# A change to a kernel

A Trainium2 kernel in raw Bass. Each change is traced through the code before it is run; then its result is given, and at the end why.

## The inputs

The reference program's inputs, by name, type and shape:

~~~text
x: float32 [8, 512, 1024]
ctx_2048: float32 [8, 512, 1024]
g_xattn: float32 [1]
g_ffn: float32 [1]
L0_xattn_time_decay: float32 [1024]
L0_xattn_time_first: float32 [1024]
L0_ffn_conv_w: float32 [1024, 2]
L0_ffn_Wq: float32 [1024, 512]
L0_ffn_Wk: float32 [1024, 512]
L0_ffn_Wv: float32 [1024, 1024]
L0_ffn_Wg: float32 [1024, 1024]
L0_ffn_router_w: float32 [16, 64, 2]
L0_ffn_Wout: float32 [1024, 1024]
~~~

## The kernel

This version passes the check below. Parts that the changes do not touch are left out, as marked.

~~~python
from contextlib import ExitStack
import concourse.bass as bass
from concourse import mybir
F32 = mybir.dt.float32
F16 = mybir.dt.float16
BF16 = mybir.dt.bfloat16
ALU = mybir.AluOpType
ACT = mybir.ActivationFunctionType
AX_X = mybir.AxisListType.X
AMAX = bass.bass_isa.ReduceOp.max
P = 128
NB = 8
TT = P // NB
SEG = TT + 1
C = 1024
KC = C // P
SQ = 32
CB = C // SQ
BB = SQ // TT
HALF = C // 2
H = 16
DK = 32
DV = 64
HG = 4
NG = H // HG
EPS = 1e-5
SHIFT = 40.0
U_MAX = 87.0
TINY = 1e-30
LN_BOUND = float(C) ** 0.5
HEAD_BOUND = float(DV) ** 0.5
W_TOP = 2.0 ** 14
H_TOP = 2.0 ** 15
G_TOP = 2.0 ** 14
UNITS = ("q", "k", "v0", "v1", "g0", "g1", "o0", "o1")
UQ, UK, UV, UG, UO = 0, 1, 2, 4, 6
def flamingo_layer(nc, x, ctxt, g_xattn, g_ffn, decay_cols, first_cols, conv_cols, w_q, w_k, w_v, w_g,
                   router, w_out, identity, causal, cos_rows, sin_rows, count_rows, head_rows, out):
    T = x.shape[1]
    N = T // TT
    LOOPED = (N - 3) // 3 * 3
    w_src = [w_q, w_k, w_v[:, 0:HALF], w_v[:, HALF:C], w_g[:, 0:HALF], w_g[:, HALF:C],
             w_out[:, 0:HALF], w_out[:, HALF:C]]
    with ExitStack() as ctx:
        def sb(name, shape, dt=F32):
            return ctx.enter_context(nc.sbuf_tensor(name, shape, dt))
        def bank(name):
            return ctx.enter_context(nc.psum_tensor(name, [P, HALF], F32))
        def sem(name):
            return ctx.enter_context(nc.semaphore(name))
        w_hi = sb("w_hi", [P, len(UNITS), KC, HALF], F16)
        w_lo = sb("w_lo", [P, len(UNITS), KC, HALF], F16)
        x_ring = sb("x_ring", [P, 3, C])
# ... lines 54 to 56 left out
        seg = sb("seg", [P, CB * BB * SEG])
        fa = sb("fa", [P, C])
        fb = sb("fb", [P, C])
        h_hi = sb("h_hi", [P, C], F16)
        h_lo = sb("h_lo", [P, C], F16)
# ... lines 62 to 84 left out
        def col(n):
            at[0] += n
            return small[:, at[0] - n:at[0]]
        dk = col(CB)
        eu = col(CB)
        cw0, cw1 = col(KC), col(KC)
        mx = col(len(UNITS) + 1)
        sw = col(len(UNITS) + 1)
        inv = col(len(UNITS))
# ... lines 94 to 108 left out
        ctmp = col(H)
        osum = col(H)
        ossq = col(H)
        ftmp = col(H)
        fac = col(H)
        gmx = col(1)
        grc = col(1)
        gsc = col(1)
        usc = col(2)
        carry_b = sb("carry_b", [P, CB * BB])
        carry_a = sb("carry_a", [P, CB * BB])
        ps_t = (bank("ps_t0"), bank("ps_t1"))
        ps_g = (bank("ps_g0"), bank("ps_g1"))
        ps_s = (bank("ps_s0"), bank("ps_s1"))
        ps_o = (bank("ps_o0"), bank("ps_o1"))
        s_const, s_w = sem("const_loaded"), [sem(f"weight_loaded{n}") for n in range(4)]
        s_x, s_vl, s_store = sem("x_loaded"), sem("v_loaded"), sem("out_stored")
        s_max, s_wsum, s_wall, s_wsc, s_whi, s_wlo = (sem(n) for n in
            ("max_done", "wsum_done", "wbound_all", "wscale_done", "whi_done", "wlo_done"))
        s_router, s_base = sem("router_loaded"), sem("base_done")
        s_ca, s_cv, s_cp = sem("const_act"), sem("const_dve"), sem("const_pool")
        s_xnp = sem("xn_transposed")
        s_ekt, s_evt, s_yt = sem("ek_transposed"), sem("ev_transposed"), sem("y_transposed")
        s_qp, s_kp, s_vp, s_gp, s_up = sem("q_proj"), sem("k_proj"), sem("v_proj"), sem("g_proj"), sem("out_proj")
        s_qtp, s_ktp, s_gtp = sem("q_transposed"), sem("k_transposed"), sem("gated_transposed")
        s_cump, s_sp, s_op = sem("cum_matmul"), sem("scores_matmul"), sem("o_matmul")
        s_bn1, s_ag1, s_rs1, s_nb1, s_e, s_ev = (sem(n) for n in
            ("bn1", "aggr1", "rstd1", "nbias1", "ek_done", "ev_done"))
        s_fda, s_fdb = sem("first_den"), sem("first_num")
        s_sca, s_scb, s_sva, s_svb = sem("scan_den"), sem("scan_num"), sem("save_den"), sem("save_num")
        s_den, s_num, s_rec, s_y, s_x2 = (sem(n) for n in
            ("den_done", "num_done", "recip_done", "y_done", "x2_done"))
        s_bn2, s_ag2, s_rs2, s_nb2, s_xn = (sem(n) for n in
            ("bn2", "aggr2", "rstd2", "nbias2", "xn_done"))
        s_z, s_z2, s_pre, s_h, s_hhi, s_hlo = (sem(n) for n in
# ... lines 144 to 161 left out
        flat = "p u k n -> p (u k n)"
        stage = (w_hi[:, UO:UO + 2, :, :].rearrange(flat).bitcast(F32),
                 w_lo[:, UO:UO + 2, :, :].rearrange(flat).bitcast(F32), work[:, 0, :], work[:, 1, :])
        def wait_lo(eng, u):
            eng.wait_ge(s_wlo, u + 1)
        def unit(w, u):
            return w[:, u, :, :].rearrange("p k n -> p (k n)")
        seg_rows = seg[:, :].rearrange("p (s t) -> p s t", t=SEG)
        def cbt(ap):
            return ap.rearrange("p (c b t) -> p c b t", c=CB, b=BB)
        def per_chunk(cols, lo, hi, n):
            return cols[:, lo:hi].rearrange("p (c o) -> p c o", o=1).to_broadcast([P, hi - lo, n])
        def per_head(cols, lo, hi, n):
            return cols[:, lo:hi].rearrange("p (h o) -> p h o", o=1).to_broadcast([P, hi - lo, n])
        def by_head(ap, d):
            return ap.rearrange("p (h d) -> p h d", d=d)
        def after(eng, s, value):
            if not isinstance(value, int) or value > 0:
                eng.wait_ge(s, value)
        def pipeline(eng, step):
            step(0, 0, True, True, True, False)
            with eng.Fori(1, LOOPED + 1, 3) as i:
                for r in range(3):
                    step(i + r, (1 + r) % 3, True, True, True, True)
            for i in range(LOOPED + 1, N - 2):
                step(i, i % 3, True, True, True, True)
            step(N - 2, (N - 2) % 3, True, True, False, True)
            step(N - 1, (N - 1) % 3, True, False, False, True)
            step(N, N % 3, False, False, False, True)
        def rotate(eng, E, i, half_of_tmp, src, dst, parts, done):
            scratch = tmp[:, half_of_tmp * HALF:(half_of_tmp + 1) * HALF]
# ... lines 193 to 202 left out
            eng.wait_ge(parts, 3 * (i + 1))
            E.tensor_tensor(dst, dst, scratch, ALU.add).then_inc(done, 1)
        @block.sync
        def _(sp):
            def load_x(j, slot):
                sp.dma_start(x_ring[:, slot, :], x[:, bass.ds(j * TT, TT), :]).then_inc(s_x, 16)
            def load_v(j):
                sp.dma_start(vx[:, :], ctxt[:, bass.ds(j * TT, TT), :]).then_inc(s_vl, 16)
            def load_unit(u):
                if u >= 4:
                    sp.wait_ge(s_whi, u - 3)
                    wait_lo(sp, u - 4)
                sp.dma_start(stage[u % 4].rearrange("p (k n) -> p k n", k=KC),
                             w_src[u].rearrange("(k p) n -> p k n", p=P)).then_inc(s_w[u % 4], 16)
            load_x(0, 0)
            load_v(0)
            for dst, src in ((dk, decay_cols), (eu, first_cols), (cw0, conv_cols[0]), (cw1, conv_cols[1]),
                             (ident[:, :], identity), (tg[:, 0:1], g_xattn.to_broadcast([P, 1])),
                             (tg[:, 1:2], g_ffn.to_broadcast([P, 1]))):
                sp.dma_start(dst, src).then_inc(s_const, 16)
            load_unit(0)
            load_unit(1)
            sp.wait_ge(s_x, 16)
            load_x(1, 1)
            load_unit(2)
            load_unit(3)
            for dst, src in ((causal_m[:, :], causal), (cos2[:, :], cos_rows), (sin2[:, :], sin_rows),
                             (cnt_c[:, :], count_rows), (head_m[:, :], head_rows),
                             (router_d[:, :], router[0:1, :].to_broadcast([P, C])),
                             (x_ring[:, 2, :], router[1:2, :].to_broadcast([P, C]))):
                sp.dma_start(dst, src).then_inc(s_router, 16)
            load_unit(4)
            load_unit(5)
            sp.wait_ge(s_xnp, 2)
            load_v(1)
            load_unit(6)
            load_unit(7)
            sp.wait_ge(s_base, 1)
            def step(i, slot, main, nxt, nxt2, prev):
                if prev:
                    after(sp, s_fin, 2 * i)
                    sp.dma_start(out[:, bass.ds((i - 1) * TT, TT), :], x_ring[:, (slot + 2) % 3, :])\
                      .then_inc(s_store, 16)
                if nxt2:
                    after(sp, s_store, 16 * i)
                    load_x(i + 2, (slot + 2) % 3)
                    after(sp, s_xnp, 2 * (i + 2))
                    load_v(i + 2)
            pipeline(sp, step)
            sp.wait_ge(s_store, 16 * N)
        @block.tensor
        def _(pe):
            def transposes(dst, src, s):
                for n in range(4):
                    last = nc.tensor.transpose(dst[:, n * P:(n + 1) * P], src[:, n * P:(n + 1) * P], ident[:, :])
                last.then_inc(s, 1)
            def project(dst, a_hi, a_lo, u, s, part=None):
                for kc in range(KC) if part is None else range(part * KC // 2, (part + 1) * KC // 2):
                    hi, lo = (a[:, kc * P:(kc + 1) * P] for a in (a_hi, a_lo))
                    nc.tensor.matmul(dst[:, :], hi, w_hi[:, u, kc, :], start=(kc == 0), stop=False)
                    nc.tensor.matmul(dst[:, :], hi, w_lo[:, u, kc, :], start=False, stop=False)
                    last = nc.tensor.matmul(dst[:, :], lo, w_hi[:, u, kc, :], start=False, stop=(kc == KC - 1))
                if part != 0:
                    last.then_inc(s, 1)
            def unit_ready(i, u):
                if isinstance(i, int) and i == 0:
                    pe.wait_ge(s_whi, u + 1)
                    wait_lo(pe, u)
            def step(i, slot, main, nxt, nxt2, prev):
                n, p = i + 1, i - 1
                if main:
# ... lines 274 to 314 left out
                if main and prev:
                    sign_sums(i)
                if nxt and not main:
                    xn_transposes(n, p, main, prev)
                if main:
                    for g in range(2):
# ... lines 321 to 325 left out
                        for part in range(2):
# ... lines 327 to 333 left out
                            elif (g, part) != (1, 1):
                                if (g, part) == (0, 1) and not prev:
                                    scores(i, 0)
                                    scores(i, 1)
                                if (g, part) == (0, 1) and nxt:
                                    xn_transposes(n, p, main, prev)
                                values(i, g)
# ... lines 341 to 343 left out
            def sign_sums(i):
                after(pe, s_sgn, i + 1)
                after(pe, s_p, 4 * i)
                nc.tensor.matmul(ps_s[0][:, 0:H], causal_m[:, :], sgn, start=True, stop=True).then_inc(s_cump, 1)
            def xn_transposes(n, p, main, prev):
                for g in range(2):
                    after(pe, s_xn, 2 * n + g + 1)
                    if main:
                        after(pe, (s_qt, s_kt)[g], n)
                    transposes(ps_t[g], vx[:, g * HALF:(g + 1) * HALF], s_xnp)
            def scores(i, g):
                after(pe, s_qb, 4 * i + g + 1)
                after(pe, s_kt, i + 1)
                after(pe, s_p, 4 * i + g - 1)
                if g == 0:
                    after(pe, s_cum, i + 1)
                nc.tensor.matmul(ps_s[g % 2][:, :], k_sb[:, g * P:(g + 1) * P], q_blk[g % 2],
                                 start=True, stop=True).then_inc(s_sp, 1)
            def values(i, g):
                after(pe, s_p, 4 * i + g + 1)
                after(pe, s_sv, i + 1)
                after(pe, s_o, 4 * i + g - 1)
                if g < 2:
                    after(pe, s_gtlo, 2 * i)
                for h in range(HG):
                    last = nc.tensor.matmul(ps_o[g % 2][:, h * P:(h + 1) * P], probs[g % 2][:, h * P:(h + 1) * P],
                                            v2[:, g * HG + h, :, :].rearrange("p s d -> p (s d)"),
                                            start=True, stop=True)
                last.then_inc(s_op, 1)
            pe.wait_ge(s_const, 16 * 7)
            step(-1, 2, False, True, True, False)
            pipeline(pe, step)
        @block.scalar
        def _(act):
            A = nc.scalar.activation
            act.wait_ge(s_const, 16 * 7)
            A(dk, dk, ACT.Exp).then_inc(s_ca, 1)
            act.wait_ge(s_ca, 1)
            A(dk, dk, ACT.Exp, scale=-1.0).then_inc(s_ca, 1)
            act.wait_ge(s_cv, 9)
            A(eu, eu, ACT.Exp).then_inc(s_ca, 1)
            A(tg, tg, ACT.Tanh).then_inc(s_ca, 1)
            A(delta[:, 0:KC], cw0, ACT.Abs).then_inc(s_ca, 1)
            A(sgn[:, 0:KC], cw1, ACT.Abs).then_inc(s_ca, 1)
            def bound_unit(u):
                act.wait_ge(s_w[u % 4], 16 * (u // 4 + 1))
                if u >= UO:
                    wait_lo(act, UG)
                A(unit(w_hi, u).bitcast(BF16), stage[u % 4], ACT.Abs, accum_out=mx[:, u:u + 1]).then_inc(s_wsum, 1)
            def split_unit(u):
                act.wait_ge(s_wsc, u + 1)
                A(unit(w_hi, u), stage[u % 4], ACT.Copy, scale=sw[:, u:u + 1]).then_inc(s_whi, 1)
            def exp_k(j, slot):
                act.wait_ge(s_nb1, j + 1)
                after(act, s_ekt, 2 * j)
                after(act, s_ev, j)
                for g in range(2):
                    part = slice(g * HALF, (g + 1) * HALF)
                    A(ek[:, part], x_ring[:, slot, part], ACT.Exp, scale=rs1, bias=nb1).then_inc(s_e, 1)
            def step(i, slot, main, nxt, nxt2, prev):
                n, p = i + 1, i - 1
                if prev:
                    after(act, s_oc, p + 1)
                    after(act, s_sp, 4 * (p + 1))
                    A(squares, o_sb, ACT.Square).then_inc(s_sq, 1)
                if main:
                    if isinstance(i, int) and i == 0:
                        wait_lo(act, UO)
                        wait_lo(act, UO + 1)
                    act.wait_ge(s_qp, i + 1)
                    after(act, s_qb, 4 * i)
                    A(q_sb, ps_g[0][:, :], ACT.Silu, scale=inv[:, UQ:UQ + 1]).then_inc(s_q, 1)
                    act.wait_ge(s_kp, i + 1)
                    after(act, s_sp, 4 * i)
                    A(k_sb, ps_g[1][:, :], ACT.Copy, scale=inv[:, UK:UK + 1]).then_inc(s_k, 1)
                if main:
                    copy_v(i, 0)
                    act.wait_ge(s_qtp, i + 1)
                    A(q_sb, ps_t[0][:, :], ACT.Copy).then_inc(s_qt, 1)
                    act.wait_ge(s_ktp, i + 1)
                    A(k_sb, ps_t[1][:, :], ACT.Copy).then_inc(s_kt, 1)
                if prev:
                    for g in range(2):
                        act.wait_ge(s_gtp, 2 * p + g + 1)
                        act.wait_ge(s_ss, p + 1)
                        A(gt_hi[:, g * HALF:(g + 1) * HALF], ps_o[g][:, :], ACT.Copy).then_inc(s_gthi, 1)
                if main:
                    copy_v(i, 1)
                    act.wait_ge(s_dl, 2 * (i + 1))
                    after(act, s_cf, i)
                    A(pr, delta, ACT.Abs).then_inc(s_th, 1)
                    act.wait_ge(s_th, 2 * i + 1)
                    A(pr, pr, ACT.Tanh, scale=0.5).then_inc(s_th, 1)
                if main:
                    q_block(i, 0)
                    q_block(i, 1)
                if nxt:
                    normed_x(n, (slot + 1) % 3)
                if main:
                    q_block(i, 2)
                    q_block(i, 3)
                    silu_gate(i, 0)
                if nxt:
                    silu_h(n)
                    split_h(n, 0)
                if main:
                    silu_gate(i, 1)
                if nxt:
                    split_h(n, 1)
                if nxt2:
                    exp_k(i + 2, (slot + 2) % 3)
            def normed_x(n, slot):
                act.wait_ge(s_nb2, n + 1)
                act.wait_ge(s_evt, 2 * (n + 1))
                for g in range(2):
                    part = slice(g * HALF, (g + 1) * HALF)
                    A(vx[:, part], x_ring[:, slot, part], ACT.Identity, scale=rs2, bias=nb2).then_inc(s_xn, 1)
            def silu_h(n):
                act.wait_ge(s_pre, n + 1)
                A(fa[:, :], fa[:, :], ACT.Silu).then_inc(s_h, 1)
            def split_h(n, g):
                act.wait_ge(s_h, n + 1)
                after(act, s_gp, 2 * n)
                A(h_hi[:, g * HALF:(g + 1) * HALF], fa[:, g * HALF:(g + 1) * HALF], ACT.Copy,
                  scale=sw[:, len(UNITS):len(UNITS) + 1]).then_inc(s_hhi, 1)
            def q_block(i, g):
                after(act, s_sp, 4 * i + g - 1)
                if g < 2:
                    after(act, s_up, 2 * i)
                act.wait_ge(s_qt, i + 1)
                for h in range(HG):
                    last = A(q_blk[g % 2][:, h * P:(h + 1) * P], q_sb[:, g * P:(g + 1) * P], ACT.Copy,
                             scale=head_m[:, h:h + 1])
                last.then_inc(s_qb, 1)
            def silu_gate(i, g):
                act.wait_ge(s_gp, 2 * i + g + 1)
                after(act, s_og, i)
                after(act, s_gm, i)
                A(sg[:, g * HALF:(g + 1) * HALF], ps_g[g][:, :], ACT.Silu,
                  scale=inv[:, UG + g:UG + g + 1]).then_inc(s_sg, 1)
            def copy_v(i, g):
                act.wait_ge(s_vp, 2 * i + g + 1)
                after(act, s_op, 4 * i)
                A(v2[:, g * 8:(g + 1) * 8, 0, :], by_head(ps_g[g][:, :], DV), ACT.Copy,
                  scale=inv[:, UV + g:UV + g + 1]).then_inc(s_vc, 1)
            exp_k(0, 0)
            bound_unit(0)
            bound_unit(1)
            split_unit(0)
            bound_unit(2)
            split_unit(1)
            bound_unit(3)
            split_unit(2)
            normed_x(0, 0)
            bound_unit(4)
            split_unit(3)
            silu_h(0)
            split_h(0, 0)
            split_h(0, 1)
            split_unit(4)
            bound_unit(5)
            split_unit(5)
            exp_k(1, 1)
            bound_unit(6)
            split_unit(6)
            split_unit(7)
            pipeline(act, step)
        @block.vector
        def _(dve):
            V = nc.vector
            U = len(UNITS)
            def scale_of(u, top, count):
                dve.wait_ge(s_wall, count)
                V.tensor_scalar(mx[:, u:u + 1], mx[:, u:u + 1], TINY, None, ALU.max).then_inc(s_sm, 1)
                dve.wait_ge(s_sm, 3 * count - 2)
                V.reciprocal(sw[:, u:u + 1], mx[:, u:u + 1]).then_inc(s_sm, 1)
                dve.wait_ge(s_sm, 3 * count - 1)
                V.tensor_scalar(sw[:, u:u + 1], sw[:, u:u + 1], top, None, ALU.mult).then_inc(s_sm, 1)
                dve.wait_ge(s_sm, 3 * count)
            def set_scale(u):
                scale_of(u, W_TOP, u + 2)
                V.tensor_scalar(inv[:, u:u + 1], mx[:, u:u + 1], mx[:, U:U + 1],
                                LN_BOUND / (W_TOP * H_TOP), ALU.mult, ALU.mult).then_inc(s_wsc, 1)
            def lo_unit(u):
                dve.wait_ge(s_whi, u + 1)
                if u >= UO:
                    wait_lo(dve, UG + 1)
                V.scalar_tensor_tensor(unit(w_lo, u), stage[u % 4], sw[:, u:u + 1], unit(w_hi, u),
                                       ALU.mult, ALU.subtract).then_inc(s_wlo, 1)
            def norm_stats(j, src, st, mv, s_bn, s_ag):
                after(dve, s_ag, j)
                for g in range(2):
                    last = V.bn_stats(st[:, 6 * g:6 * g + 6], src[:, g * HALF:(g + 1) * HALF])
                last.then_inc(s_bn, 1)
                dve.wait_ge(s_cv, 8)
                dve.wait_ge(s_bn, j + 1)
                V.bn_aggr(mv, st).then_inc(s_ag, 1)
            def recurrence_terms(n, src, carry, saved, turned, dst, first):
                after(dve, saved, n)
                V.tensor_copy(seg_rows[:, :, 0], carry[:, :]).then_inc(turned, 1)
                V.transpose(seg_rows[:, :, 1:SEG], src).then_inc(turned, 1)
                dve.wait_ge(turned, 2 * (n + 1))
                V.tensor_tensor(cbt(dst), seg_rows[:, :, 1:SEG].rearrange("p (c b) t -> p c b t", b=BB),
                                eu.rearrange("p (c o q) -> p c o q", o=1, q=1).to_broadcast([P, CB, BB, TT]),
                                ALU.mult).then_inc(first, 1)
            def scan(n, first, scanned, carry, saved):
                dve.wait_ge(first, n + 1)
                V.tensor_tensor_scan(seg[:, :], decay[:, :], seg[:, :], 0.0, ALU.mult, ALU.add).then_inc(scanned, 1)
                dve.wait_ge(scanned, n + 1)
                V.tensor_copy(carry[:, :], seg_rows[:, :, TT]).then_inc(saved, 1)
                if isinstance(n, int) and n == 0:
                    V.tensor_copy(seg_rows[:, :, 0], seg_rows[:, :, 1]).then_inc(s_y0, 1)
                    dve.wait_ge(s_y0, 1 if carry is carry_b else 2)
            def add_state(dst, done):
                rows = dst.rearrange("p (s t) -> p s t", t=TT)
                V.tensor_tensor(rows, rows, seg_rows[:, :, 0:TT], ALU.add).then_inc(done, 1)
            def step(i, slot, main, nxt, nxt2, prev):
                n, p = i + 1, i - 1
                o_h = by_head(o_sb, DV)
                if prev:
                    dve.wait_ge(s_o, 4 * (p + 1))
                    after(dve, s_oc, p)
                    V.tensor_reduce(osum, o_h, AX_X, ALU.add).then_inc(s_os, 1)
                    dve.wait_ge(s_os, p + 1)
                    V.tensor_scalar(osum, osum, 1.0 / DV, None, ALU.mult).then_inc(s_os2, 1)
                    dve.wait_ge(s_os2, p + 1)
                    V.tensor_tensor(o_h, o_h, per_head(osum, 0, H, DV), ALU.subtract).then_inc(s_oc, 1)
                if nxt:
                    denominator_terms(n)
                if prev:
                    dve.wait_ge(s_sq, p + 1)
                    V.tensor_reduce(ossq, by_head(squares, DV), AX_X, ALU.add).then_inc(s_ss, 1)
                if nxt:
                    denominator_scan(n)
                if prev:
# ... lines 579 to 584 left out
                if prev:
                    dve.wait_ge(s_f, p + 1)
                    dve.wait_ge(s_og, p + 1)
                    V.tensor_tensor(o_h, o_h, per_head(fac, 0, H, DV), ALU.mult).then_inc(s_gt, 1)
                if nxt:
                    numerator(n)
                if prev:
                    for g in range(2):
                        dve.wait_ge(s_gthi, 2 * p + g + 1)
                        part = slice(g * HALF, (g + 1) * HALF)
                        V.tensor_tensor(gt_lo[:, part], ps_o[g][:, :], gt_hi[:, part], ALU.subtract)\
                         .then_inc(s_gtlo, 1)
                if nxt:
                    recurrence_output(n, 0)
                if nxt:
                    recurrence_output(n, 1)
                if main:
                    for g in range(2):
                        dve.wait_ge(s_vr, 2 * i + g + 1)
                        V.tensor_reduce(delta[:, g * 8:(g + 1) * 8], by_head(tmp[:, g * HALF:(g + 1) * HALF], DV),
                                        AX_X, ALU.add).then_inc(s_dl, 1)
                    dve.wait_ge(s_dl, 2 * (i + 1))
                    after(dve, s_sv, i)
                    V.tensor_scalar(sgn, delta, 0.0, 2.0, ALU.is_ge, ALU.mult).then_inc(s_ob, 1)
                    dve.wait_ge(s_ob, 5 * i + 1)
                    V.tensor_scalar(sgn, sgn, -1.0, None, ALU.add).then_inc(s_sgn, 1)
                if prev:
                    dve.wait_ge(s_us, p + 1)
                    final(p, 0, (slot + 2) % 3)
                if nxt:
                    residual(n, (slot + 1) % 3)
                if main:
                    dve.wait_ge(s_cump, i + 1)
                    after(dve, s_cf, i)
                    V.tensor_tensor(ctmp, ps_s[0][:, 0:H], sgn, ALU.mult).then_inc(s_cum, 1)
                    dve.wait_ge(s_cum, i + 1)
                    V.tensor_scalar(ctmp, ctmp, cnt_c[:, :], None, ALU.add).then_inc(s_pr, 1)
                    dve.wait_ge(s_pr, 3 * i + 1)
                    V.reciprocal(ctmp, ctmp).then_inc(s_pr, 1)
                    dve.wait_ge(s_th, 2 * (i + 1))
                    V.tensor_scalar(pr, pr, 0.5 * DK ** -0.5, 0.5 * DK ** -0.5, ALU.mult, ALU.add).then_inc(s_pr, 1)
                    dve.wait_ge(s_pr, 3 * (i + 1))
                    V.tensor_tensor(coef, pr, ctmp, ALU.mult).then_inc(s_cf, 1)
                if prev:
                    final(p, 1, (slot + 2) % 3)
                if main:
                    mask(i, 0)
                    mask(i, 1)
                if nxt:
                    conv_products(n, 0)
                    conv_products(n, 1)
                if nxt:
                    conv_sum(n)
                if main:
# ... lines 639 to 642 left out
                if nxt2:
                    first_norm(i + 2, (slot + 2) % 3)
                if nxt:
                    h_low(n)
                if main:
                    head_out(i, 2)
                    head_out(i, 3)
            def final(p, g, slot):
                part = slice(g * HALF, (g + 1) * HALF)
                dve.wait_ge(s_up, 2 * p + g + 1)
                V.scalar_tensor_tensor(x_ring[:, slot, part], ps_g[g][:, :], usc[:, g:g + 1], x_ring[:, slot, part],
                                       ALU.mult, ALU.add).then_inc(s_fin, 1)
            def denominator_terms(n):
                dve.wait_ge(s_e, 2 * (n + 1))
                after(dve, s_hlo, 2 * n)
                after(dve, s_pre, n)
                recurrence_terms(n, ek[:, :], carry_b, s_sva, s_ekt, fa[:, :], s_fda)
            def denominator_scan(n):
                scan(n, s_fda, s_sca, carry_b, s_sva)
                add_state(fa[:, :], s_den)
            def numerator(n):
                dve.wait_ge(s_ev, n + 1)
                after(dve, s_yt, n)
                dve.wait_ge(s_den, n + 1)
                recurrence_terms(n, vx[:, :], carry_a, s_svb, s_evt, fb[:, :], s_fdb)
                scan(n, s_fdb, s_scb, carry_a, s_svb)
                add_state(fb[:, :], s_num)
            def recurrence_output(n, g):
                part = slice(g * HALF, (g + 1) * HALF)
                dve.wait_ge(s_den, n + 1)
                V.reciprocal(fa[:, part], fa[:, part]).then_inc(s_rec, 1)
                dve.wait_ge(s_num, n + 1)
                dve.wait_ge(s_rec, 2 * n + g + 1)
                V.tensor_tensor(fb[:, part], fb[:, part], fa[:, part], ALU.mult).then_inc(s_y, 1)
            def residual(n, slot):
                xs = x_ring[:, slot, :]
                dve.wait_ge(s_y, 2 * (n + 1))
                V.transpose(fa[:, :], fb[:, :]).then_inc(s_yt, 1)
                dve.wait_ge(s_yt, n + 1)
                V.scalar_tensor_tensor(xs, fa[:, :], tg[:, 0:1], xs, ALU.mult, ALU.add).then_inc(s_x2, 1)
                dve.wait_ge(s_x2, n + 1)
                norm_stats(n, xs, st2, mv2, s_bn2, s_ag2)
            def conv_sum(n):
                dve.wait_ge(s_z, 2 * (n + 1))
                dve.wait_ge(s_z2, 2 * (n + 1))
                now = fa[:, :].rearrange("p (c n) -> p c n", n=P)[:, :, TT:P]
                past = seg[:, 0:C].rearrange("p (c n) -> p c n", n=P)[:, :, 0:P - TT]
                V.tensor_tensor(now, now, past, ALU.add).then_inc(s_pre, 1)
            def h_low(n):
                for g in range(2):
                    dve.wait_ge(s_hhi, 2 * n + g + 1)
                    part = slice(g * HALF, (g + 1) * HALF)
                    V.scalar_tensor_tensor(h_lo[:, part], fa[:, part], sw[:, U:U + 1], h_hi[:, part],
                                           ALU.mult, ALU.subtract).then_inc(s_hlo, 1)
            def conv_products(n, g):
                dve.wait_ge(s_x2, n + 1)
                dve.wait_ge(s_num, n + 1)
                dve.wait_ge(s_xnp, 2 * n + g + 1)
                V.tensor_tensor(fa[:, g * HALF:(g + 1) * HALF].rearrange("p (c n) -> p c n", n=P),
                                ps_t[g][:, :].rearrange("p (c n) -> p c n", n=P),
                                per_chunk(cw1, 4 * g, 4 * g + 4, P), ALU.mult).then_inc(s_z, 1)
                V.tensor_tensor(seg[:, g * HALF:(g + 1) * HALF].rearrange("p (c n) -> p c n", n=P),
                                ps_t[g][:, :].rearrange("p (c n) -> p c n", n=P),
                                per_chunk(cw0, 4 * g, 4 * g + 4, P), ALU.mult).then_inc(s_z2, 1)
            def mask(i, g):
                dve.wait_ge(s_sp, 4 * i + g + 1)
                after(dve, s_op, 4 * i + g - 1)
                if g < 2:
                    dve.wait_ge(s_ktp, i + 1)
                V.tensor_tensor(probs[g % 2].rearrange("p (h l) -> p h l", h=HG),
                                ps_s[g % 2][:, :].rearrange("p (h l) -> p h l", h=HG),
                                causal_m[:, :].rearrange("p (o l) -> p o l", o=1)
                                .to_broadcast([P, HG, P]), ALU.mult).then_inc(s_p, 1)
            def gate_scale(i):
                dve.wait_ge(s_sg, 2 * (i + 1))
                after(dve, s_us, i)
                V.tensor_reduce(gmx, sg, AX_X, ALU.max, apply_absolute_value=True).then_inc(s_gm, 1)
                dve.wait_ge(s_gm, i + 1)
                V.tensor_scalar(gmx, gmx, TINY, None, ALU.max).then_inc(s_gm2, 1)
                dve.wait_ge(s_gm2, i + 1)
                after(dve, s_gs, i)
# ... lines 724 to 727 left out
                V.tensor_scalar(gsc, grc, G_TOP / HEAD_BOUND, None, ALU.mult).then_inc(s_gs, 1)
            def first_norm(j, slot):
                dve.wait_ge(s_x, 16 * (j + 1))
                norm_stats(j, x_ring[:, slot, :], st1, mv1, s_bn1, s_ag1)
            def head_out(i, g):
                dve.wait_ge(s_op, 4 * i + g + 1)
                after(dve, s_gtp, 2 * i)
                both = ps_o[g % 2][:, :].rearrange("p (h s d) -> p h s d", h=HG, s=2)
                part = by_head(tmp[:, g * HG * DV:(g + 1) * HG * DV], DV)
                V.tensor_tensor(part, both[:, :, 1, :], per_head(sgn, g * HG, (g + 1) * HG, DV), ALU.mult)\
                 .then_inc(s_ob, 1)
                dve.wait_ge(s_ob, 5 * i + g + 2)
                V.tensor_tensor(by_head(o_sb[:, g * HG * DV:(g + 1) * HG * DV], DV), both[:, :, 0, :], part,
                                ALU.add).then_inc(s_o, 1)
            for cols, value in ((nhalf, -0.5), (eps_c, EPS), (dv_c, 1.0 / DV), (shift1, -SHIFT), (shift2, 0.0)):
                V.memset(cols, value).then_inc(s_cv, 1)
            V.memset(carry_a[:, :], 0.0).then_inc(s_cv, 1)
            V.memset(carry_b[:, :], 0.0).then_inc(s_cv, 1)
            V.memset(decay[:, :], 0.0).then_inc(s_cv, 1)
            dve.wait_ge(s_const, 16 * 7)
            V.tensor_scalar(eu, eu, U_MAX, None, ALU.min).then_inc(s_cv, 1)
            first_norm(0, 0)
            dve.wait_ge(s_cv, 9)
            dve.wait_ge(s_ca, 6)
            V.tensor_copy(cbt(decay[:, :])[:, :, :, 1:SEG],
                          dk.rearrange("p (c o q) -> p c o q", o=1, q=1).to_broadcast([P, CB, BB, TT]))\
             .then_inc(s_cv, 1)
            V.tensor_tensor(delta[:, 0:KC], delta[:, 0:KC], sgn[:, 0:KC], ALU.add).then_inc(s_cv, 1)
            dve.wait_ge(s_cv, 11)
            V.tensor_reduce(mx[:, U:U + 1], delta[:, 0:KC], AX_X, ALU.max).then_inc(s_max, 1)
            scale_of(U, H_TOP / LN_BOUND, 1)
            denominator_terms(0)
            denominator_scan(0)
            numerator(0)
            set_scale(0)
            recurrence_output(0, 0)
            recurrence_output(0, 1)
            set_scale(1)
            lo_unit(0)
            residual(0, 0)
            set_scale(2)
            lo_unit(1)
            set_scale(3)
            conv_products(0, 0)
            conv_products(0, 1)
            conv_sum(0)
            first_norm(1, 1)
            set_scale(4)
            lo_unit(2)
            h_low(0)
            lo_unit(3)
            set_scale(5)
            lo_unit(4)
            dve.wait_ge(s_router, 16 * 7)
            V.tensor_tensor(router_d[:, :], router_d[:, :], x_ring[:, 2, :], ALU.subtract).then_inc(s_base, 1)
            dve.wait_ge(s_w[(U - 1) % 4], 32)
            V.tensor_reduce(mx[:, U - 1:U], stage[(U - 1) % 4], AX_X, ALU.max,
                            apply_absolute_value=True).then_inc(s_max, 1)
            set_scale(6)
            set_scale(7)
            lo_unit(5)
            lo_unit(6)
            for g in range(2):
                V.tensor_scalar(base[:, g:g + 1], mx[:, UO + g:UO + g + 1], tg[:, 1:2], 1.0 / W_TOP,
                                ALU.mult, ALU.mult).then_inc(s_base, 1)
            lo_unit(7)
            dve.wait_ge(s_base, 3)
            pipeline(dve, step)
        @block.gpsimd
        def _(pool):
            G = nc.gpsimd
            U = len(UNITS)
            def bound_all(u, s, count):
                pool.wait_ge(s, count)
                G.partition_all_reduce(mx[:, u:u + 1], mx[:, u:u + 1], P, AMAX).then_inc(s_wall, 1)
            def norm_scale(j, mv, ve, rs, nm, nb, shift, s_ag, s_rs, s_nb):
                pool.wait_ge(s_ag, j + 1)
                G.tensor_tensor(ve, mv[:, 1:2], eps_c[:, 0:1], ALU.add).then_inc(s_rs, 1)
                pool.wait_ge(s_rs, 3 * j + 1)
                G.tensor_tensor(rs, ve, nhalf[:, 0:1], ALU.pow).then_inc(s_rs, 1)
                pool.wait_ge(s_rs, 3 * j + 2)
                after(pool, s_nb, j)
                G.tensor_tensor(nm, mv[:, 0:1], rs, ALU.mult).then_inc(s_rs, 1)
                pool.wait_ge(s_rs, 3 * j + 3)
                G.tensor_tensor(nb, shift, nm, ALU.subtract).then_inc(s_nb, 1)
            def first_scale(j):
                norm_scale(j, mv1, ve1, rs1, nm1, nb1, shift1, s_ag1, s_rs1, s_nb1)
            def second_scale(j):
                norm_scale(j, mv2, ve2, rs2, nm2, nb2, shift2, s_ag2, s_rs2, s_nb2)
            def exp_kv(j):
                pool.wait_ge(s_e, 2 * (j + 1))
                pool.wait_ge(s_vl, 16 * (j + 1))
                G.tensor_tensor(vx[:, :], vx[:, :], ek[:, :], ALU.mult).then_inc(s_ev, 1)
            def head_factors(p):
                pool.wait_ge(s_ss, p + 1)
                pool.wait_ge(s_cf, p + 1)
                G.tensor_tensor(ftmp, coef, coef, ALU.mult).then_inc(s_fp, 1)
                pool.wait_ge(s_fp, 6 * p + 1)
                G.tensor_tensor(ftmp, ftmp, ossq, ALU.mult).then_inc(s_fp, 1)
                pool.wait_ge(s_fp, 6 * p + 2)
                G.tensor_tensor(ftmp, ftmp, dv_c, ALU.mult).then_inc(s_fp, 1)
                pool.wait_ge(s_fp, 6 * p + 3)
                G.tensor_tensor(ftmp, ftmp, eps_c, ALU.add).then_inc(s_fp, 1)
                pool.wait_ge(s_fp, 6 * p + 4)
                G.tensor_tensor(fac, ftmp, nhalf, ALU.pow).then_inc(s_fp, 1)
                pool.wait_ge(s_fp, 6 * p + 5)
                G.tensor_tensor(fac, fac, coef, ALU.mult).then_inc(s_fp, 1)
                pool.wait_ge(s_fp, 6 * p + 6)
                pool.wait_ge(s_gs, p + 1)
                G.tensor_tensor(fac, fac, gsc.to_broadcast([P, H]), ALU.mult).then_inc(s_f, 1)
            def step(i, slot, main, nxt, nxt2, prev):
                n, p = i + 1, i - 1
                if prev:
                    head_factors(p)
                    pool.wait_ge(s_sq, p + 1)
                    pool.wait_ge(s_sg, 2 * (p + 1))
                    G.tensor_tensor(o_sb, o_sb, sg, ALU.mult).then_inc(s_og, 1)
                if main:
                    pool.wait_ge(s_k, i + 1)
                    after(pool, s_op, 4 * i)
                    after(pool, s_o, 4 * i)
                    rotate(pool, G, i, 1, k_sb, rot_k, s_r1k, s_rk)
                    pool.wait_ge(s_rk, i + 1)
                    pool.wait_ge(s_rq, i + 1)
                    for g in range(2):
                        pool.wait_ge(s_vc, 2 * i + g + 1)
                        G.tensor_tensor(by_head(tmp[:, g * HALF:(g + 1) * HALF], DV), v2[:, g * 8:(g + 1) * 8, 0, :],
                                        by_head(router_d[:, g * HALF:(g + 1) * HALF], DV), ALU.mult)\
                         .then_inc(s_vr, 1)
                if nxt:
                    second_scale(n)
                if main:
                    pool.wait_ge(s_sgn, i + 1)
                    G.tensor_tensor(v2[:, :, 1, :], v2[:, :, 0, :], per_head(sgn, 0, H, DV), ALU.mult)\
                     .then_inc(s_sv, 1)
                if nxt2:
                    first_scale(i + 2)
                if nxt2:
                    exp_kv(i + 2)
            pool.wait_ge(s_cv, 8)
            first_scale(0)
            bound_all(U, s_max, 1)
            exp_kv(0)
            for u in range(4):
                bound_all(u, s_wsum, u + 1)
            second_scale(0)
            bound_all(4, s_wsum, 5)
            first_scale(1)
            bound_all(5, s_wsum, 6)
            exp_kv(1)
            bound_all(6, s_wsum, 7)
            bound_all(U - 1, s_max, 2)
            pool.wait_ge(s_router, 16 * 7)
            pool.wait_ge(s_base, 1)
            pipeline(pool, step)
_INPUTS = ("x", "ctx_2048", "g_xattn", "g_ffn", "decay", "first", "conv", "wq", "wk", "wv", "wg", "router", "wout",
           "identity", "causal", "cos", "sin", "count", "heads")
def _shape_constants():
    import numpy as np
    f = np.float32
    t, b = np.arange(P) % TT, np.arange(P) // TT
    inv_freq = (f(1.0) / f(10000.0) ** (np.arange(0, DK, 2, dtype=f) / f(DK))).astype(f)
    angle = b.astype(f)[:, None] * inv_freq[None, :]
    cos, sin = np.cos(angle).astype(f), np.sin(angle).astype(f)
    return {
        "identity": np.eye(P, dtype=f),
        "causal": ((t[:, None] == t[None, :]) & (b[:, None] <= b[None, :])).astype(f),
# ... lines 895 to 899 left out
def kernel(**inputs):
# ... lines 901 to 904 left out
    layout = {
        "x": a["x"], "ctx_2048": a["ctx_2048"],
        "g_xattn": a["g_xattn"].reshape(1, 1), "g_ffn": a["g_ffn"].reshape(1, 1),
        "decay": np.tile(a["L0_xattn_time_decay"].reshape(CB, SQ).T, (P // SQ, 1)),
        "first": np.tile(a["L0_xattn_time_first"].reshape(CB, SQ).T, (P // SQ, 1)),
# ... lines 910 to 916 left out
    for name in _INPUTS:
        arr = np.ascontiguousarray(layout[name])
        arrays[f"in_{name}"] = arr
        args.append(nc.dram_tensor(f"in_{name}", arr.shape, mybir.dt.from_np(arr.dtype), kind="ExternalInput").ap())
    out = nc.dram_tensor("out", a["x"].shape, F32, kind="ExternalOutput").ap()
    flamingo_layer(nc, *args, out)
    r = run_bass_kernel_spmd(nc, [arrays], core_ids=[0])
    return r.results[0]["out"]
~~~

## The check

Each version is built for the chip and then run in the instruction-level simulator with its race detector on. The run must end, and the outputs must be finite and agree with the reference within bounds. A version can fail by a data race, a semaphore race, a deadlock, NaN or inf, wrong values, a read of memory that it has not written, or a refusal by the build. The simulator fills memory that was never written with NaN and refuses most reads of bytes that still belong to an earlier tile.

## Change 1, to the kernel above

~~~diff
--- before.py
+++ after.py
@@ -125,7 +125,7 @@
         s_x, s_vl, s_store = sem("x_loaded"), sem("v_loaded"), sem("out_stored")
         s_max, s_wsum, s_wall, s_wsc, s_whi, s_wlo = (sem(n) for n in
             ("max_done", "wsum_done", "wbound_all", "wscale_done", "whi_done", "wlo_done"))
-        s_router, s_base = sem("router_loaded"), sem("base_done")
+        s_router, s_base, s_wpart = sem("router_loaded"), sem("base_done"), sem("wsum_part")
         s_ca, s_cv, s_cp = sem("const_act"), sem("const_dve"), sem("const_pool")
         s_xnp = sem("xn_transposed")
         s_ekt, s_evt, s_yt = sem("ek_transposed"), sem("ev_transposed"), sem("y_transposed")
@@ -222,22 +222,22 @@
                 sp.dma_start(dst, src).then_inc(s_const, 16)
             load_unit(0)
             load_unit(1)
+            load_unit(2)
+            load_unit(3)
+            load_unit(4)
             sp.wait_ge(s_x, 16)
             load_x(1, 1)
-            load_unit(2)
-            load_unit(3)
+            load_unit(5)
             for dst, src in ((causal_m[:, :], causal), (cos2[:, :], cos_rows), (sin2[:, :], sin_rows),
                              (cnt_c[:, :], count_rows), (head_m[:, :], head_rows),
                              (router_d[:, :], router[0:1, :].to_broadcast([P, C])),
                              (x_ring[:, 2, :], router[1:2, :].to_broadcast([P, C]))):
                 sp.dma_start(dst, src).then_inc(s_router, 16)
-            load_unit(4)
-            load_unit(5)
             sp.wait_ge(s_xnp, 2)
             load_v(1)
             load_unit(6)
             load_unit(7)
-            sp.wait_ge(s_base, 1)
+            sp.wait_ge(s_wpart, 4)
             def step(i, slot, main, nxt, nxt2, prev):
                 if prev:
                     after(sp, s_fin, 2 * i)
@@ -387,11 +387,20 @@
             A(sgn[:, 0:KC], cw1, ACT.Abs).then_inc(s_ca, 1)
             def bound_unit(u):
                 act.wait_ge(s_w[u % 4], 16 * (u // 4 + 1))
+                if u < UO:
+                    A(unit(w_hi, u).bitcast(BF16), stage[u % 4], ACT.Abs, accum_out=mx[:, u:u + 1])\
+                     .then_inc(s_wsum, 1)
+                    return
+                act.wait_ge(s_base, 1)
+                free = x_ring[:, 2, :].bitcast(BF16)
+                for g in range(2):
+                    after(act, s_wpart, 2 * (u - UO) + g)
+                    A(free, stage[u % 4][:, g * 2 * C:(g + 1) * 2 * C], ACT.Abs,
+                      accum_out=osum[:, 2 * (u - UO) + g:2 * (u - UO) + g + 1]).then_inc(s_wpart, 1)
+            def split_unit(u):
+                act.wait_ge(s_wsc, u + 1)
                 if u >= UO:
                     wait_lo(act, UG)
-                A(unit(w_hi, u).bitcast(BF16), stage[u % 4], ACT.Abs, accum_out=mx[:, u:u + 1]).then_inc(s_wsum, 1)
-            def split_unit(u):
-                act.wait_ge(s_wsc, u + 1)
                 A(unit(w_hi, u), stage[u % 4], ACT.Copy, scale=sw[:, u:u + 1]).then_inc(s_whi, 1)
             def exp_k(j, slot):
                 act.wait_ge(s_nb1, j + 1)
@@ -488,25 +497,26 @@
                   scale=inv[:, UV + g:UV + g + 1]).then_inc(s_vc, 1)
             exp_k(0, 0)
             bound_unit(0)
+            split_unit(0)
             bound_unit(1)
-            split_unit(0)
             bound_unit(2)
             split_unit(1)
             bound_unit(3)
+            bound_unit(4)
             split_unit(2)
+            split_unit(3)
             normed_x(0, 0)
-            bound_unit(4)
-            split_unit(3)
+            split_unit(4)
+            bound_unit(5)
+            split_unit(5)
             silu_h(0)
             split_h(0, 0)
             split_h(0, 1)
-            split_unit(4)
-            bound_unit(5)
-            split_unit(5)
-            exp_k(1, 1)
             bound_unit(6)
+            bound_unit(7)
             split_unit(6)
             split_unit(7)
+            exp_k(1, 1)
             pipeline(act, step)
         @block.vector
         def _(dve):
@@ -612,11 +622,14 @@
                     dve.wait_ge(s_us, p + 1)
                     final(p, 0, (slot + 2) % 3)
                 if nxt:
-                    residual(n, (slot + 1) % 3)
+                    output_transpose(n)
                 if main:
                     dve.wait_ge(s_cump, i + 1)
                     after(dve, s_cf, i)
                     V.tensor_tensor(ctmp, ps_s[0][:, 0:H], sgn, ALU.mult).then_inc(s_cum, 1)
+                if nxt:
+                    residual(n, (slot + 1) % 3)
+                if main:
                     dve.wait_ge(s_cum, i + 1)
                     V.tensor_scalar(ctmp, ctmp, cnt_c[:, :], None, ALU.add).then_inc(s_pr, 1)
                     dve.wait_ge(s_pr, 3 * i + 1)
@@ -674,10 +687,11 @@
                 dve.wait_ge(s_num, n + 1)
                 dve.wait_ge(s_rec, 2 * n + g + 1)
                 V.tensor_tensor(fb[:, part], fb[:, part], fa[:, part], ALU.mult).then_inc(s_y, 1)
+            def output_transpose(n):
+                dve.wait_ge(s_y, 2 * (n + 1))
+                V.transpose(fa[:, :], fb[:, :]).then_inc(s_yt, 1)
             def residual(n, slot):
                 xs = x_ring[:, slot, :]
-                dve.wait_ge(s_y, 2 * (n + 1))
-                V.transpose(fa[:, :], fb[:, :]).then_inc(s_yt, 1)
                 dve.wait_ge(s_yt, n + 1)
                 V.scalar_tensor_tensor(xs, fa[:, :], tg[:, 0:1], xs, ALU.mult, ALU.add).then_inc(s_x2, 1)
                 dve.wait_ge(s_x2, n + 1)
@@ -758,34 +772,32 @@
             scale_of(U, H_TOP / LN_BOUND, 1)
             denominator_terms(0)
             denominator_scan(0)
+            set_scale(0)
             numerator(0)
-            set_scale(0)
+            lo_unit(0)
+            set_scale(1)
             recurrence_output(0, 0)
+            set_scale(2)
             recurrence_output(0, 1)
-            set_scale(1)
-            lo_unit(0)
-            residual(0, 0)
-            set_scale(2)
             lo_unit(1)
             set_scale(3)
+            output_transpose(0)
+            residual(0, 0)
+            set_scale(4)
+            lo_unit(2)
+            lo_unit(3)
+            set_scale(5)
             conv_products(0, 0)
             conv_products(0, 1)
             conv_sum(0)
-            first_norm(1, 1)
-            set_scale(4)
-            lo_unit(2)
-            h_low(0)
-            lo_unit(3)
-            set_scale(5)
-            lo_unit(4)
             dve.wait_ge(s_router, 16 * 7)
             V.tensor_tensor(router_d[:, :], router_d[:, :], x_ring[:, 2, :], ALU.subtract).then_inc(s_base, 1)
-            dve.wait_ge(s_w[(U - 1) % 4], 32)
-            V.tensor_reduce(mx[:, U - 1:U], stage[(U - 1) % 4], AX_X, ALU.max,
-                            apply_absolute_value=True).then_inc(s_max, 1)
+            first_norm(1, 1)
+            h_low(0)
+            lo_unit(4)
             set_scale(6)
+            lo_unit(5)
             set_scale(7)
-            lo_unit(5)
             lo_unit(6)
             for g in range(2):
                 V.tensor_scalar(base[:, g:g + 1], mx[:, UO + g:UO + g + 1], tg[:, 1:2], 1.0 / W_TOP,
@@ -838,10 +850,10 @@
             def step(i, slot, main, nxt, nxt2, prev):
                 n, p = i + 1, i - 1
                 if prev:
-                    head_factors(p)
                     pool.wait_ge(s_sq, p + 1)
                     pool.wait_ge(s_sg, 2 * (p + 1))
                     G.tensor_tensor(o_sb, o_sb, sg, ALU.mult).then_inc(s_og, 1)
+                    head_factors(p)
                 if main:
                     pool.wait_ge(s_k, i + 1)
                     after(pool, s_op, 4 * i)
@@ -868,15 +880,18 @@
             first_scale(0)
             bound_all(U, s_max, 1)
             exp_kv(0)
-            for u in range(4):
+            for u in range(5):
                 bound_all(u, s_wsum, u + 1)
             second_scale(0)
-            bound_all(4, s_wsum, 5)
+            bound_all(5, s_wsum, 6)
             first_scale(1)
-            bound_all(5, s_wsum, 6)
+            for u in range(UO, U):
+                n = u - UO
+                pool.wait_ge(s_wpart, 2 * (n + 1))
+                G.tensor_tensor(mx[:, u:u + 1], osum[:, 2 * n:2 * n + 1], osum[:, 2 * n + 1:2 * n + 2], ALU.add)\
+                 .then_inc(s_wsum, 1)
+                bound_all(u, s_wsum, u + 1)
             exp_kv(1)
-            bound_all(6, s_wsum, 7)
-            bound_all(U - 1, s_max, 2)
             pool.wait_ge(s_router, 16 * 7)
             pool.wait_ge(s_base, 1)
             pipeline(pool, step)
~~~

### Trace

1. The hunks in order.
 - Semaphores: `s_wpart` is added.
 - SP: units 2 to 4 load before `load_x(1, 1)`, and unit 5 before the router loads. The wait before the pipeline changes from `s_base >= 1` to `s_wpart >= 4`.
 - ACT `bound_unit`: units 6 and 7 go in halves, with junk output to `x_ring[:, 2, :]` and sums to `osum[:, 0:4]`. `wait_lo(act, UG)` moves to `split_unit`. The prologue is reordered, with `exp_k(1, 1)` last.
 - DVE: `output_transpose` is split from `residual`, the `ctmp` product sits between them, and the prologue is reordered. The `tensor_reduce` for unit 7 goes.
 - Pool: `head_factors` moves after the `o_sb` product. Bounds for units 6 and 7 come from an add of `osum` columns. `exp_kv(1)` moves last.

2. SP prologue. `load_unit(4)` waits `s_whi >= 1` and `s_wlo >= 1`. It now stands before `load_x(1, 1)`, unit 5 and the router loads. Can that cycle?
 - `s_whi` 1 is `split_unit(0)`, which needs `s_wsc` 1 from `set_scale(0)`, which needs `s_wall >= 2`.
 - `s_wall` 1 is `bound_all(U)` after `s_max` 1. Pool then runs `exp_kv(0)`, needing `s_e` 2 and `s_vl` 16, and then `bound_all(0)` after `s_wsum` 1.
 - ACT runs `exp_k(0, 0)`, `bound_unit(0)`, `split_unit(0)`. DVE runs `denominator_terms(0)`, `denominator_scan(0)`, `set_scale(0)`, `numerator(0)`, `lo_unit(0)`. None needs a later SP load, so unit 4 issues.

3. `load_unit(5)` waits `s_whi` 2 and `s_wlo` 2.
 - ACT: `bound_unit(1)`, `bound_unit(2)`, `split_unit(1)` needs `s_wsc` 2, with `s_wall` 3 from Pool u=1.
 - DVE: `set_scale(1)`, `recurrence_output(0, 0)`, `set_scale(2)` needing `s_wall` 4 (unit 2, already bounded), `recurrence_output(0, 1)`, `lo_unit(1)`. Then `s_wlo` is 2.
 - The write to `w_hi` unit u by `bound_unit` precedes `split_unit(u)`, and the latter follows `s_wsc`, which follows the bound's `s_wsum`. Ordered.

4. ACT next: `bound_unit(3)`, then `bound_unit(4)`, which waits `s_w[0] >= 32`. Unit 4's load needed only step 2. `split_unit(2)` needs `s_wsc` 3, `split_unit(3)` needs `s_wsc` 4 from `set_scale(3)` with `s_wall` 5. `normed_x(0, 0)` waits `s_nb2` 1.
 - DVE: `output_transpose(0)`, `residual(0, 0)` give `s_ag2` 1. Pool passes its five bounds, then `second_scale(0)`.
 - `set_scale(4)` needs `s_wall` 6 from Pool u=4, available after `bound_unit(4)`. `lo_unit(2)` and `lo_unit(3)` need `s_whi` 3 and 4, available.

5. `set_scale(5)` needs `s_wall` 7, from Pool `bound_all(5)` after `s_wsum` 6, from ACT `bound_unit(5)`. ACT order is `normed_x(0, 0)`, `split_unit(4)` (`s_wsc` 5), `bound_unit(5)` needing `s_w[1] >= 32`, already issued by step 3. Pool has passed `second_scale(0)`. The chain advances. `split_unit(5)` follows `s_wsc` 6.

6. PE prologue `step(-1, ...)` transposes x_n after `s_xn`, giving `s_xnp` 2; part of its lines are left out. DVE `conv_products(0, g)` waits `s_xnp`. `conv_sum(0)` gives `s_pre` 1, and ACT `silu_h(0)` follows. SP reaches `s_xnp >= 2` after the router loads, and `load_v(1)` overwrites `vx` after its readers, the transposes.
 - `load_unit(6)` waits `s_whi` 3 and `s_wlo` 3; `load_unit(7)` waits 4 and 4. `stage[2]` and `stage[3]` are `work`, whose last earlier readers are `lo_unit(2)` and `lo_unit(3)`. Both complete.

7. `stage[0]` and `stage[1]` lie in `w_hi` and `w_lo` of units 6 and 7. Unit 4's data in `stage[0]` is read by `lo_unit(4)`, unit 5's in `stage[1]` by `lo_unit(5)`. `split_unit(6)` writes `w_hi` unit 6, half of `stage[0]`. It now waits `wait_lo(act, UG)`, which is `s_wlo >= 5`, so `lo_unit(4)` is done. The new bounds write no `w_hi`. `lo_unit(6)` waits `wait_lo(dve, UG + 1)`, `s_wlo >= 6`.

8. New junk buffer: `x_ring[:, 2, :]` is P x 1024 F32, bitcast to 2048 BF16; each half is `g * 2 * C` to `(g + 1) * 2 * C`, 2048 of 4096. Shapes match. Slot 2 holds router row 1 until DVE's subtract, and `act.wait_ge(s_base, 1)` covers that. The subtract waits `s_router` 112 first. Successive junk writes are ordered by `after(act, s_wpart, ...)`: values 0, 1, 2, 3.
 - Next writer: SP `load_x(2, 2)` in step 0, behind `s_wpart >= 4`. The count is four increments, all from ACT in order. `s_wpart` 4 also implies the subtract. Closed.

9. Is `osum` otherwise busy? DVE's first `tensor_reduce` into it is in `step(1)`, after `s_o >= 4`. Pool's adds read it at waits 2 and 4. `s_o` 4 comes from `head_out(0, ...)`, after the DVE prologue, whose `set_scale(7)` waited `s_wall` 9, after both Pool adds.

10. Pool's add writes `mx[:, u:u + 1]` with `s_wsum` 7, then `bound_all` waits 7; for u=7, 8 and 8. Does ACT's increment of `s_wsum` mix? ACT gives exactly 1 to 6, and `bound_all(5)` waited 6 before the adds. `s_wall` is 8 and 9, matching `set_scale(6)` and `set_scale(7)`. The accumulated sum of absolute values bounds the maximum, a looser bound for unit 7 than before. `set_scale(7)` uses the same value in `sw` and `inv`, and `base` uses `mx[:, 7]`, so scaling stays consistent. The fp16 lo part still carries the residue.

11. Does the DVE reach its subtract before ACT needs `s_base` 1? DVE: `conv_sum(0)`, router wait, subtract, `first_norm(1, 1)`, `h_low(0)` needing `s_hhi` 1 and 2 from ACT before `bound_unit(6)`. Then `lo_unit(4)`, `set_scale(6)`. `first_norm(1, 1)` writes `st1` after `s_ag1 >= 1` and waits `s_x >= 32`. Could `mv1` be overwritten before Pool's `first_scale(0)` read it? That ran before `bound_all(U)`, whose `s_wall` 1 DVE passed.
 - `set_scale(6)`: Pool must pass `first_scale(1)`, needing `s_ag1` 2, given. `rs1` and `nb1` are rewritten there; exp for j=0 must be done. `after(pool, s_nb, j)` is only Pool's own count, but `exp_kv(0)` waited `s_e` 2. Closed.

12. Tail: ACT `split_unit(6)` and `(7)` follow `s_wsc` 7 and 8; DVE's `lo_unit(5)` stands between `set_scale(6)` and `(7)` and needs only `s_whi` 6. `lo_unit(6)` needs `s_whi` 7. ACT `exp_k(1, 1)` waits `s_nb1` 2, `s_ekt` 2 and `s_ev` 1. Pool `exp_kv(1)` needs `s_e` 4 and `s_vl` 32. `s_e` 4 comes after ACT's splits, and Pool owes those nothing more. DVE's `denominator_terms(1)` waits `s_e` 4. No cycle.

13. The readers of `x_ring` slot 1: ACT `exp_k(1, 1)` relied on `s_x` through `s_nb1` 2, from `s_ag1` 2, after `s_x` 32. `load_x(1)` still follows `s_x` 16, so increments do not mix. Slot 1 is next changed by `residual(1, 1)`, behind `s_y`, which follows `s_e`.

14. Steady DVE: `output_transpose(n)` writes `fa`, then the `ctmp` product touches neither `fa` nor `fb`, then `residual` waits `s_yt`. Does the `s_cump` wait now hold back something PE needs first? `s_cump` needs `sign_sums(i)`: `s_sgn` i+1, given earlier in the DVE step, and `s_p >= 4i` from the prior step. In step 0 `sign_sums` is not behind `if main and prev`; its place is in left-out lines, and `if nxt and not main` does not apply. From the printed lines, for `not prev` `xn_transposes` comes after `scores(i, 0)`, which waits `s_cum`. So the product before the residual matches PE order. In steady steps PE runs `sign_sums(i)` before the last group loop and `xn_transposes` at (0, 1), after it. `s_up` for `final(p, 0)` precedes, unchanged.
 - Pool's `second_scale(n)` needs `s_ag2` after the product; PE owes `s_cump` nothing from Pool beyond `s_vr`, earlier.

15. Pool: `head_factors(p)` after the `o_sb` product. That product waits `s_sq` p+1 and `s_sg` 2(p+1); `s_sg` comes from the prior ACT step. ACT's Square waits `s_oc`. The product needs only these. DVE waits `s_f` and `s_og` together, and both arrive in either order. `s_gs` p+1 is from the same DVE step, ahead of its `s_f` wait. ACT `silu_gate` waits `s_og`, earlier now. Does anything infer `head_factors` completion from `s_og`? DVE next writes `ossq` after the `s_f` wait, and `coef` too. `gsc` is rewritten by `gate_scale` in the next DVE step, after the `s_f` wait of this one. The squares' reader is DVE, unchanged.

16. Remaining check: `s_base` is incremented three times by DVE; ACT and Pool wait 1, DVE 3, all consistent. `s_max` falls to one increment and one wait. ACT's first junk write to slot 2 while `load_x(2)` waits is ordered. `squares` and `free` do not meet in time.

17. Weighing: no fault stands. The riskiest new access is the junk write into `x_ring` slot 2, between router row 1 and `load_x(2, 2)`. It is closed by `act.wait_ge(s_base, 1)` on one side and `sp.wait_ge(s_wpart, 4)` on the other. Residual risk lies in the left-out lines of `step` and in `sign_sums` for step 0. The forecast is a pass.

Verdict before the run: it passes the check (chance of passing: 82 in 100).

### Result

The version failed with a semaphore race.

~~~text
SemaphoreRace: SP (I-89) increments semaphore 105:x_loaded from 32 to 48 and is not ordered after DVE (I-3507)'s wait for it >= 32, which can be met by SP (I-69) (incremented it to 32) and also by this update: on hardware the wait may pass after either.
~~~

## Trying a fix

The message says that SP's I-89 takes `s_x` from 32 to 48 while nothing orders it after DVE's wait for at least 32. The count is 16 per load, so I-89 is `load_x(2, 2)` of step 0, I-69 is `load_x(1, 1)`, and I-3507 is the wait in `first_norm(1, 1)`. Before the change that norm stood ahead of the router subtract, and SP waited `s_base` 1. The change moves the norm behind the subtract and makes SP wait `s_wpart` 4, which ACT reaches from `s_base` 1 and the weight loads alone. For the checker, neither the DVE wait nor the increment of `load_x(1, 1)` is ordered before I-89. A repair can supply one of these orders. An SP wait for `s_x` 32 supplies the second and keeps the new DVE order. The other printed `load_x` and `load_v` waits have their chains.

~~~diff
--- before.py
+++ after.py
@@ -239,4 +239,5 @@
             load_unit(7)
             sp.wait_ge(s_wpart, 4)
+            sp.wait_ge(s_x, 32)
             def step(i, slot, main, nxt, nxt2, prev):
                 if prev:
~~~

The increment to 48 now follows both loads that the DVE wait counts, so that wait can be met only by them. `load_x(1, 1)` was issued earlier on SP, and its one wait before it is for `s_x` 16, so the new wait cannot close a cycle. No count or buffer changes. Later x loads follow `s_store`, hence `final` and the earlier norm. The risk left is a second fault in the reordered prologue or in left-out lines, judged small. Chance of passing: 88 in 100.

The patched version passed the check.

The run confirms that the semaphore race is gone; the patched version was not run on a chip. The SP wait cures it by real ordering and gives up only issuing `load_x(2, 2)` before tile 1 has landed. Putting `first_norm(1, 1)` back above the subtract is another place. "the weight loads alone" is false: ACT also passes `silu_h(0)`. "its one wait" is false: `load_unit(4)` waits `s_whi` 1 and `s_wlo` 1 first.

## Why change 1 failed

The deciding rule is the checker's: an update that could meet a wait without being counted by it must be ordered after that wait, or after the increments that the wait counted. The first half is in the message; the passing run bears out the second, which the added line supplies.

Before the change, `sp.wait_ge(s_base, 1)` supplied the first half.

On a chip, two loads in flight can mix their increments, by the Trainium skill's DMA page. Here ACT has already waited for unit 7, queued later by SP, with 128 as the slowest dimension on both sides. By that page its 16 ordered increments follow earlier writes, so tile 1 has likely landed. This disagrees with the message's "on hardware"; not run.

The trace in hindsight. Step 13 is where it went wrong: "`load_x(1)` still follows `s_x` 16, so increments do not mix." It tested only the pair 16 and 32. It never tested the pair 32 and 48.

Step 8 met the decisive load, "SP `load_x(2, 2)` in step 0, behind `s_wpart >= 4`", but asked only who owns slot 2. It counted four increments and closed.

Step 11 printed the new order, "router wait, subtract, `first_norm(1, 1)`", and checked `st1` and `mv1`, not the lost ordering. Step 16 called the `s_base` waits "all consistent" by counts, passing over the removed `sp.wait_ge(s_base, 1)`.

In `step(0, ...)`, `after(sp, s_store, 16 * i)` waits for nothing at i = 0. With the two orders of the DVE prologue, and with no wait on the way to `s_wpart` 4 that needs DVE past `first_norm(1, 1)` or waits for `s_x` 32, that line pointed to the race before the run. Step 17's "no fault stands" is false for the same reason: it weighed who owns slot 2, not the count of `s_x`.

To carry over. When a change moves a semaphore wait past the increment that another engine used as its gate, or replaces that gate, take each wait that the gate used to order, and list every increment on its semaphore, by a DMA or by an engine, that could meet it without being counted by it. Check that each is still ordered after the wait, or after the increments that the wait counts.
